# A change to a kernel

A Trainium2 kernel in raw Bass. Each change is traced through the code before it is run; then its result is given, and at the end why.

## The inputs

From the reference program:

~~~python
kernel_name = 'mk_early_fusion_embed_d1_tok_img1024_r4_a88a71'
~~~

The reference program's inputs, by name, type and shape:

~~~text
x: float32 [8, 64, 256, 4]
x_txt: int32 [8, 128]
L0_tok_Wq_w: float32 [64, 64]
L0_tok_Wq_b: float32 [64]
L0_tok_Wk_w: float32 [64, 64]
L0_tok_Wk_b: float32 [64]
L0_tok_Wv_w: float32 [64, 64]
L0_tok_Wv_b: float32 [64]
L0_tok_w_bias: float32 [256, 256]
L0_tok_out_w: float32 [256, 256]
L0_tok_out_b: float32 [256]
L0_tok_ln_g: float32 [256]
L0_tok_ln_b: float32 [256]
L0_tok_local_mask: bool [256, 256]
L0_txt_W_E: float32 [50257, 256]
L0_attn_Wq: float32 [256, 256]
L0_attn_bq: float32 [256]
L0_attn_Wk: float32 [256, 256]
L0_attn_bk: float32 [256]
L0_attn_Wv: float32 [256, 256]
L0_attn_bv: float32 [256]
L0_attn_Wo: float32 [256, 256]
L0_attn_bo: float32 [256]
L0_attn_emb_rel_k: float32 [1, 9, 16]
L0_attn_emb_rel_v: float32 [1, 9, 16]
L0_ffn_Wg: float32 [8, 256, 256]
L0_ffn_Wu: float32 [8, 256, 256]
L0_ffn_Wd: float32 [8, 256, 256]
L0_ffn_Wr: float32 [256, 8]
L0_ffn_temperature: float32 [1]
~~~

## The kernel

This version passes the check below. Parts that the changes do not touch are left out, as marked.

~~~python
from contextlib import ExitStack
import numpy as np
import concourse.bass as bass
from concourse import mybir
F32 = mybir.dt.float32
F32R = mybir.dt.float32r
BF16 = mybir.dt.bfloat16
I32 = mybir.dt.int32
U8 = mybir.dt.uint8
ALU = mybir.AluOpType
ACT = mybir.ActivationFunctionType
AX = mybir.AxisListType.X
P = 128
NB = 8
F, L, H = 64, 256, 4
E = H * F
KT = E // P
TXT = 128
T = L + TXT
TT = T // P
IT = L // P
AH, AD = 16, 16
WIN = 4
NJ = 2 * WIN + 1
NE = 8
# ... lines 26 to 28 left out
KST = SLOTS * AD
Q_PART = [0, 0, 1, 0, 2, 1]
K_PART = [0, 1, 0, 2, 0, 1]
BL = 32
WD_ = BL + 2 * WIN
ROW = WD_ * AH
BT = 64
WB = BT + 2 * WIN
ROWB = WB * AH
RJ = NJ * AH
# ... lines 39 to 43 left out
GRP = 4
PTS = 6
VC = AD + 1
EPS = 1e-5
ITEMS = AH * TT // 2
WINS = P // BL
# ... lines 50 to 61 stand in the diff
CENTER = float(np.float32(1.0 / np.e))
class Signal:
    def __init__(self, sem, n, unit=1, first=0):
        self.sem, self.n, self.unit, self.first = sem, n, unit, first
    def at(self, b, k):
        return b * (self.n * self.unit) + k * self.unit + self.first
def fusion_block(nc, a, out):
# ... lines 69 to 75 left out
    def sig(name, n, unit=1, first=0):
        return Signal(sem(name), n, unit, first)
    with ctx:
# ... lines 79 to 82 left out
        earlier = sb("earlier", [P, NE, NE])
# ... lines 84 to 87 left out
        out_w = sb("out_w", [P, KT, E])
        ln_g = sb("ln_g", [P, E])
        ln_b = sb("ln_b", [P, E])
        bv_all = sb("bv_all", [P, E])
        bo_all = sb("bo_all", [P, E])
        bq4 = sb("bq4", [P, KT])
        bk1 = sb("bk1", [P, KT])
        w_q = sb("w_q", [P, KT, E])
        w_k = sb("w_k", [P, KT, E])
        w_v = sb("w_v", [P, KT, E])
        w_o = sb("w_o", [P, KT, E])
        rel_k = sb("rel_k", [P, KT, NJ, AH])
        rel_v0 = sb("rel_v0", [P, AH, AD])
        rel_v1 = sb("rel_v1", [RJ - P, AH, AD])
        wg_hi = sb("wg_hi", [P, NE, KT, FI], F32R)
        wg_lo = sb("wg_lo", [P, NE, KT, FI], F32R)
        wu_hi = sb("wu_hi", [P, NE, KT, FI], F32R)
        wu_lo = sb("wu_lo", [P, NE, KT, FI], F32R)
        w_d = sb("w_d", [P, NE, FT, E])
        w_r = sb("w_r", [P, KT, NE])
        wr_hi = sb("wr_hi", [P, KT, NE], F32R)
        wr_lo = sb("wr_lo", [P, KT, NE], F32R)
# ... lines 110 to 112 left out
        txt_row = sb("txt_row", [P, E])
        hid = sb("hid", [P, TT, E])
# ... lines 115 to 121 left out
        o_sb = sb("o_sb", [P, AH // GRP, T])
        res = sb("res", [P, TT, E])
        x2_hi = sb("x2_hi", [P, KT, T], F32R)
        x2_lo = sb("x2_lo", [P, KT, T], F32R)
        wgt = sb("wgt", [P, TT, NE])
# ... lines 127 to 137 left out
        Z = sb("scratch", [P, ZF])
        def zone(start, *dims, rows=P):
            n = int(np.prod(dims))
            v = Z[0:rows, start:start + n]
            names = "abcd"[:len(dims)]
            if len(dims) > 1:
                v = v.rearrange(f"p ({' '.join(names)}) -> p {' '.join(names)}",
                                **{c: d for c, d in zip(names[1:], dims[1:])})
            return v
        p_t = zone(0, PTS, TT, TP)[:, :, :, PAD:PAD + T]
        ek, ekv = zone(0, IT, E), zone(512, IT, E)
        eq, dd, y_t = zone(1024, KT, L), zone(1536, KT, L), zone(2048, KT, L)
        xn = zone(4928, TT, E)
        xn_t = zone(5696, KT, T)
        qf, kf = zone(2304, KT, T), zone(3072, KT, T)
        rest = zone(4928, KT, T)
        rel_log = zone(3840, TT, RJ)
        parts = [Z[:, at:at + KT * T // 2].bitcast(BF16).rearrange("p (m t) -> p m t", m=KT)
# ... lines 156 to 163 stand in the diff
        rpair = zone(6720, TT, NE, NE)
        rpair2 = zone(6920, TT, NE, NE)
        emb_k_rows = zone(7640, NJ)
        emb_v_rows0, emb_v_rows1 = zone(7656, AD), zone(7672, AD)
        staged_w = [zone(n * NE // 2 * KT * FI, NE // 2, KT, FI) for n in range(2)]
        rel_log_b = Z[:, 4272:4272 + TT * RJ // 2].bitcast(BF16).rearrange("p (i r) -> p i r", i=TT)
        BAND_AT = ZF - TT * ROWB // 2
        band_t = Z[:, BAND_AT:ZF].bitcast(BF16).rearrange("p (i w h) -> p i w h", i=TT, h=AH)
# ... lines 172 to 177 stand in the diff
        d_band_s = nc.dram_tensor("d_band_s", [BAND], F32, kind="Internal").ap()
        d_band_w = nc.dram_tensor("d_band_w", [BAND], F32, kind="Internal").ap()
        def dram(t, offset, *dims):
            return bass.AP(tensor=t.tensor, offset=offset, ap=[list(d) for d in dims])
        loaded = [sem(f"loaded{g}") for g in range(3)]
# ... lines 183 to 214 left out
        win_done = sig("win_done", WINS * AH // 2)
        pv_done = sig("pv_done", AH // GRP)
        o_copied = sig("o_copied", AH // GRP)
        win_out = sig("win_out", 4, 16)
        relw_in = sig("relw_in", 3, 16)
# ... lines 220 to 227 stand in the diff
        res_ready = sig("res_ready", TT)
        ln3 = sig("ln3", 3 * TT)
        x2_pe, x2_hi_done, x2_lo_done = sig("x2_pe", 2), sig("x2_hi_done", 2), sig("x2_lo_done", 2)
        r_pe = sig("r_pe", 1)
        r_act = sig("r_act", 3)
        R_STEPS = 24
        r_dve = sig("r_dve", R_STEPS)
        gate_pe, up_pe = sig("gate_pe", NE * FT), sig("up_pe", NE * FT)
        silu_done = sig("silu_done", NE * FT)
        h_done = sig("h_done", NE * FT)
        down_pe = sig("down_pe", 2 * NE)
        acc_done = sig("acc_done", NE * TT, first=1)
        stored = sig("stored", 1, 16, first=16)
        units = [("gate", 0), ("up", 0), ("gate", 1), ("up", 1)]
        for e in range(NE):
            if e + 1 < NE:
                units += [("gate", 2 * e + 2), ("up", 2 * e + 2)]
            units += [("down", e, 0), ("down", e, 1)]
            if e + 1 < NE:
                units += [("gate", 2 * e + 3), ("up", 2 * e + 3)]
        after = {"up": "hidden", "down": "accumulate"}
# ... lines 249 to 251 left out
        def schedule(attention, ffn):
            left = list(units) if ffn else []
            steps = []
            late, owed = [], []
            seen = {"up": 0, "down": 0}
            def flush():
                while late:
                    steps.append(late.pop(0))
            def fill(n):
                for _ in range(min(n, len(left))):
# ... lines 262 to 268 stand in the diff
                        seen[unit[0]] += 1
# ... lines 270 to 276 stand in the diff
            for name, n in FILL_MIX:
                if name not in LATE_STEPS or ffn:
                    steps.append((name,))
                fill(n)
                if name == "mix_out" and not ffn:
                    steps.append(("prepare",))
            if not ffn:
                steps.append(("weights",))
            for n in range(ITEMS):
                steps.append(("maxima", n))
                fill(FILL_MAXIMA[n])
# ... lines 288 to 299 stand in the diff
                steps.append(("attend", n, dict(seen)))
                g, at = divmod(n - 7, 6)
                if g >= 0 and at < TT:
                    steps.append(("values", g, at, dict(seen)))
                if n >= 9 and (n - 9) % 6 == 0:
                    steps.append(("copy", (n - 9) // 6))
# ... lines 306 to 319 stand in the diff
                part = parts.get(step[0])
                if part is not None:
                    part(f if step[0] in LATE_STEPS else b, *step[1:])
            for s in schedule(True, False):
                do(s, 0, None)
# ... lines 325 to 329 left out
        def acc_of(parts):
            return TT * (parts // 2) + 2 * (parts % 2)
# ... lines 332 to 335 left out
        def _(sp):
            groups = [[
# ... lines 338 to 343 left out
                (wkv[F:F + 1, 0:F], a["L0_tok_Wk_b"].unsqueeze(0)),
                (wkv[F:F + 1, F:2 * F], a["L0_tok_Wv_b"].unsqueeze(0)),
                (wq_t[0:F, :], a["tok_wq_t"]), (wq_t[F:F + 1, :], a["L0_tok_Wq_b"].unsqueeze(0)),
# ... lines 347 to 366 left out
            for r in range(P // AD):
                groups[2].append((emb_k_rows[AD * r:AD * (r + 1)],
                                  a["L0_attn_emb_rel_k"].rearrange("o j d -> d (o j)")))
            for j in range(NJ):
                rows = slice(AH * j, AH * (j + 1)) if j < P // AH else slice(0, AH)
                at = emb_v_rows0 if j < P // AH else emb_v_rows1
                groups[2].append((at[rows], dram(emb_v, j * AD, (0, AH), (1, AD))))
            def load(g):
                assert len(groups[g]) == N_LOADS[g]
                with nc.allow_non_contiguous_dma(reason="small bias and embedding columns, once"):
                    for dst, src in groups[g]:
                        sp.dma_start(dst, src).then_inc(loaded[g], 16)
            load(0)
            def mix_in(b):
# ... lines 381 to 405 left out
            def project_rel(b):
# ... lines 407 to 412 left out
                def stack(st, base, order):
                    for n in range(SLOTS):
                        sp.dma_start(
                            st[AD * n:AD * (n + 1)],
                            d_parts[base + order[n]].rearrange("(h d) t -> d h t", d=AD)
# ... lines 418 to 423 left out
                for c in range(P // BT):
                    sp.dma_start(
                        dram(d_band_t, c * BT * ROWB, (ROWB + AH, BT), (P * ROWB, TT), (1, RJ)),
# ... lines 427 to 437 left out
                for i in range(TT):
                    sp.dma_start(
                        dram(d_band_s, LEAD + (i * P) * (ROW + AH) - WIN * ROW + WIN * AH,
                             (ROW + AH, P), (ROW, NJ), (1, AH)),
                        rel_log[:, i].rearrange("p (j h) -> p j h", j=NJ)).then_inc(rel_s_out.sem, 16)
# ... lines 443 to 452 left out
            def weights(b):
                sp.wait_ge(proj_pe.sem, proj_pe.at(b, 10))
                sp.wait_ge(consts, N_CONSTS)
                for n in range(4):
                    half = slice(n % 2 * NE // 2, (n % 2 + 1) * NE // 2)
# ... lines 458 to 461 left out
            def negate(b, half, seen):
                sp.wait_ge(neg_act.sem, neg_act.at(b, half + 1))
                sp.wait_ge(neg_dve.sem, neg_dve.at(b, half + 1))
                sp.dma_start(d_neg[half].rearrange("i h t -> h i t"), neg_max[:]
                             ).then_inc(neg_out.sem, 16)
# ... lines 467 to 473 stand in the diff
                        dram(d_band_w, LEAD + c * BPITCH, (ROW, BL), (P // BL * BPITCH, TT), (1, ROW)),
                        band_w[c * BL:(c + 1) * BL].rearrange("p i w h -> p i (w h)")
                    ).then_inc(win_out.sem, 16)
                sp.wait_ge(win_out.sem, win_out.at(b, 4))
                sp.wait_ge(pv_done.sem, pv_done.at(b, AH // GRP))
                for i in range(TT):
                    sp.dma_start(
                        rel_w[:, i].rearrange("p (j h) -> p j h", j=NJ),
                        dram(d_band_w, LEAD + (i * P) * (ROW + AH) - WIN * ROW + WIN * AH,
                             (ROW + AH, P), (ROW, NJ), (1, AH))).then_inc(relw_in.sem, 16)
            def store(f):
                sp.wait_ge(acc_done.sem, acc_done.at(f, NE * TT))
                sp.dma_start(out[f].rearrange("(i p) e -> p i e", p=P), res[:]).then_inc(stored.sem, 16)
            rounds(sp, {"mix_in": mix_in, "prepare": prepare, "project_rel": project_rel,
                        "weights": weights, "negate": negate, "turn_weights": windows_back,
# ... lines 489 to 491 left out
        def _(pe):
            def turn(dst, src, rows=P):
                return pe.transpose(dst, src, ident[0:rows, 0:rows])
            pe.wait_ge(loaded[0], 16 * N_LOADS[0])
            pe.wait_ge(ew_exp, 1)
            for si in range(IT):
                for ti in range(IT):
                    last = turn(S[:, si, ti * P:(ti + 1) * P],
                                Z[:, 1024 + ti * L + si * P:1024 + ti * L + (si + 1) * P])
                last.then_inc(ew_turned, 1)
            def mix_in(b):
# ... lines 503 to 515 left out
            def mix_sums(b):
# ... lines 517 to 519 left out
                for m in range(KT):
                    for i in range(IT):
                        mm = pe.matmul(O[:, m * L:(m + 1) * L], ek[:, i, m * P:(m + 1) * P],
# ... lines 523 to 530 left out
            def mix_out(b):
# ... lines 532 to 535 left out
                for i in range(IT):
                    for k in range(KT):
                        pe.matmul(S[:, 1, i * E:(i + 1) * E], y_t[:, k, i * P:(i + 1) * P], out_w[:, k, :],
                                  start=(k == 0), stop=False, skip_group_check=True)
                    for h in range(H):
                        mm = pe.matmul(S[:, 1, i * E + h * F:i * E + (h + 1) * F],
# ... lines 542 to 544 left out
            def turned(src, ready, steps, done, b, bank=0):
                pe.wait_ge(ready.sem, ready.at(b, steps))
                for k in range(KT):
                    for i in range(TT):
                        last = turn(S[:, bank + k, i * P:(i + 1) * P], src[:, i, k * P:(k + 1) * P])
                    last.then_inc(done.sem, 1)
            def turn_norm(b):
                turned(xn, ln2, 3 * TT, xt_pe, b)
            banks = [S[:, 2], S[:, 0], S[:, 1], O]
            def project_qk(b):
# ... lines 555 to 563 left out
            def project_rel(b):
                for i, copied in enumerate((2, 2, 4)):
                    pe.wait_ge(proj_act.sem, proj_act.at(b, copied))
                    for m in range(KT):
                        mm = pe.matmul(banks[i][:, 0:RJ], qf[:, m, i * P:(i + 1) * P],
# ... lines 569 to 571 left out
            def project_v(b):
                for i in range(TT):
                    pe.wait_ge(proj_act.sem, proj_act.at(b, 5 + i))
                    for k in range(KT):
                        mm = pe.matmul(banks[(3 + i) % 4][:, 0:E], xn_t[:, k, i * P:(i + 1) * P],
                                       w_v[:, k, :], start=(k == 0), stop=(k == KT - 1))
                    mm.then_inc(proj_pe.sem, 1)
            def maxima(b, n):
# ... lines 580 to 586 left out
                for l, (h, i) in enumerate(tiles_of(n)):
# ... lines 588 to 590 left out
                    for c in range(P // BT):
                        rows = slice(c * BT, (c + 1) * BT)
                        first, last = i * P + c * BT == 0, i * P + (c + 1) * BT == T
                        w0, w1 = (WIN if first else 0), (WB - WIN if last else WB)
# ... lines 595 to 603 left out
            def negate(b, half, seen):
                pe.wait_ge(max_done.sem, max_done.at(b, (half + 1) * ITEMS // 2))
                if seen["down"]:
                    pe.wait_ge(acc_done.sem, acc_done.at(b - 1, acc_of(seen["down"])))
                if half:
                    pe.wait_ge(neg_dve.sem, neg_dve.at(b, half))
                for i in range(TT):
                    last = turn(S[0:AH // 2, 5, i * P:(i + 1) * P],
                                maxima_sb[:, i, half * AH // 2:(half + 1) * AH // 2])
                last.then_inc(neg_pe.sem, 1)
            def negated(b, half):
                pe.wait_ge(neg_dve.sem, neg_dve.at(b, half + 1))
            def attend(b, n, seen):
# ... lines 617 to 621 left out
                if n == 2:
                    pe.wait_ge(neg_dve.sem, neg_dve.at(b, 2))
                    if seen["down"]:
                        pe.wait_ge(acc_done.sem, acc_done.at(b - 1, acc_of(seen["down"])))
                if n >= 3:
                    pe.wait_ge(exp_done.sem, exp_done.at(b, n - 2))
                for l, (h, i) in enumerate(tiles_of(n)):
# ... lines 629 to 631 left out
            def values(b, g, i, seen):
                if i == 0:
# ... lines 634 to 636 left out
                    elif seen["up"]:
                        pe.wait_ge(h_done.sem, h_done.at(b - 1, seen["up"]))
                for l in range(GRP):
                    h = GRP * g + l
                    mm = pe.matmul(S[32 * l:32 * l + VC, 6 + g % 2, 0:T], v_one[:, i, h, :],
                                   p_t[:, h % PTS, i, :], start=(i == 0), stop=(i == TT - 1),
# ... lines 643 to 677 stand in the diff
                for i in range(TT):
                    dst = D[:, i // 2, (i % 2) * E:(i % 2 + 1) * E]
                    for k in range(KT):
                        mm = pe.matmul(dst, attn_t[:, k, i * P:(i + 1) * P], w_o[:, k, :],
                                       start=(k == 0), stop=(k == KT - 1))
                    mm.then_inc(wo_pe.sem, 1)
            def turn_x2(b):
                turned(xn2, ln3, 3 * TT, x2_pe, b, 6)
            def router(b):
# ... lines 687 to 689 left out
                for i in range(TT):
                    n = 0
                    for xs, ws in ((x2_hi, wr_hi), (x2_hi, wr_lo), (x2_lo, wr_hi)):
                        for k in range(KT):
                            mm = pe.matmul(S[:, 5, i * NE:(i + 1) * NE], xs[:, k, i * P:(i + 1) * P],
# ... lines 695 to 697 left out
            def hidden_tile(f, n, dst, hi, lo, done, free):
# ... lines 699 to 702 left out
                for ws, xs in ((hi, x2_hi), (hi, x2_lo), (lo, x2_hi)):
                    for k in range(KT):
                        mm = pe.matmul(dst[:, 0:T], ws[:, e, k, m * P:(m + 1) * P], xs[:, k, :],
# ... lines 706 to 708 left out
            def gate(f, n):
                hidden_tile(f, n, G, wg_hi, wg_lo, gate_pe, silu_done)
            def up(f, n):
                hidden_tile(f, n, U, wu_hi, wu_lo, up_pe, h_done)
            def down(f, e, part):
# ... lines 714 to 717 left out
                if e:
                    pe.wait_ge(acc_done.sem, acc_done.at(f, acc_of(2 * e - 1 + part)))
                for i in ((0, 1), (2,))[part]:
                    for m in range(FT):
                        mm = pe.matmul(D[:, i // 2, (i % 2) * E:(i % 2 + 1) * E],
                                       hT[:, (FT * e + m) % 3, i * P:(i + 1) * P], w_d[:, e, m, :],
                                       start=(m == 0), stop=(m == FT - 1))
                mm.then_inc(down_pe.sem, 1)
            rounds(pe, {"mix_in": mix_in, "mix_sums": mix_sums, "mix_out": mix_out,
# ... lines 727 to 733 stand in the diff
        def _(act):
            act.wait_ge(wb_masked, 1)
            nc.scalar.activation(zone(1024, IT, L), zone(0, IT, L), ACT.Exp).then_inc(ew_exp, 1)
            act.wait_ge(ew_turned, IT)
            nc.scalar.activation(ew_t[:], S[:, 0:IT, 0:L], ACT.Copy).then_inc(ew_ready, 1)
            def mix_in(b):
# ... lines 740 to 747 left out
            def prepare(b):
                act.wait_ge(loaded[2], 16 * N_LOADS[2])
                nc.scalar.activation(bq4[:], bq4[:], ACT.Copy, scale=AD ** -0.5).then_inc(consts, 1)
                nc.scalar.activation(wr_hi[:], w_r[:], ACT.Copy).then_inc(wr_high, 1)
            def turn_norm(b):
                if not later(b):
                    act.wait_ge(consts, N_CONSTS)
                for k in range(KT):
                    act.wait_ge(xt_pe.sem, xt_pe.at(b, k + 1))
                    nc.scalar.activation(xn_t[:, k], S[:, k, 0:T], ACT.Copy).then_inc(xt_act.sem, 1)
            banks = [S[:, 2], S[:, 0], S[:, 1], O]
            def project_qk(b):
                for n in range(4):
                    act.wait_ge(proj_pe.sem, proj_pe.at(b, n + 1))
                    dst, bias, scale = (qf, bq4, AD ** -0.5) if n < 2 else (kf, bk1, 1.0)
                    nc.scalar.activation(dst[:, n % 2], banks[n][:, 0:T], ACT.Identity,
                                         bias=bias[:, n % 2:n % 2 + 1], scale=scale
                                         ).then_inc(proj_act.sem, 1)
                    if n == 1:
                        act.wait_ge(proj_act.sem, proj_act.at(b, 2))
                        nc.scalar.activation(parts[0], qf, ACT.Copy).then_inc(proj_act.sem, 1)
            def project_rel(b):
                for i in range(TT):
                    act.wait_ge(proj_pe.sem, proj_pe.at(b, 5 + i))
                    nc.scalar.activation(rel_log[:, i], banks[i][:, 0:RJ], ACT.Copy
                                         ).then_inc(proj_act.sem, 1)
                act.wait_ge(proj_act.sem, proj_act.at(b, 5))
                nc.scalar.activation(parts[3], kf, ACT.Copy).then_inc(proj_act.sem, 1)
                act.wait_ge(proj_act.sem, proj_act.at(b, 8))
                nc.scalar.activation(rel_log_b, rel_log, ACT.Copy).then_inc(proj_act.sem, 1)
            def weights(b):
                for n in range(4):
                    hi = (wg_hi, wu_hi)[n // 2]
                    act.wait_ge(gu_loaded[n], 16)
                    nc.scalar.activation(hi[:, n % 2 * NE // 2:(n % 2 + 1) * NE // 2], staged_w[n % 2],
                                         ACT.Copy).then_inc(gu_high, 1)
            def negate(b, half, seen):
# ... lines 785 to 789 left out
                nc.scalar.activation(neg_max[:, 0], S[0:AH // 2, 5, 0:T], ACT.Copy, scale=-1.0
                                     ).then_inc(neg_act.sem, 1)
            def attend(b, n, seen):
# ... lines 793 to 796 left out
                if h >= PTS and n % 3 == 0:
                    act.wait_ge(pv_done.sem, pv_done.at(b, (h - PTS) // GRP + 1))
                    act.wait_ge(win_done.sem, win_done.at(b, WINS * ((h - PTS) // 2 + 1)))
                s0 = h % PTS
                dst = p_t[:, s0:s0 + 2, i, :] if h2 > h else p_t[:, s0, 0:2, :]
                c0 = 2 * (n % 3)
                nc.scalar.activation(dst, S[:, c0:c0 + 2, PAD:PAD + T], ACT.Exp).then_inc(exp_done.sem, 1)
# ... lines 804 to 814 stand in the diff
                    nc.scalar.activation(attn_t[:, k], S[:, k, 0:T], ACT.Copy).then_inc(at_act.sem, 1)
            def turn_x2(b):
                for k in range(KT):
                    act.wait_ge(x2_pe.sem, x2_pe.at(b, k + 1))
                    nc.scalar.activation(x2_hi[:, k], S[:, 6 + k, 0:T], ACT.Copy).then_inc(x2_hi_done.sem, 1)
            def router(b):
                act.wait_ge(r_pe.sem, r_pe.at(b, 1))
                nc.scalar.activation(rt[0], S[:, 5, 0:TT * NE].rearrange("p (i e) -> p i e", i=TT),
                                     ACT.Exp, scale=neg_temp[:]).then_inc(r_act.sem, 1)
                act.wait_ge(r_dve.sem, r_dve.at(b, R_DIST))
                nc.scalar.activation(rt[4], rt[3], ACT.Exp, scale=-1.0 / 0.1).then_inc(r_act.sem, 1)
                nc.scalar.activation(rt[5], rt[3], ACT.Exp, scale=-1.0 / 0.3).then_inc(r_act.sem, 1)
            def gate(f, n):
# ... lines 828 to 831 left out
            rounds(act, {"mix_in": mix_in, "prepare": prepare, "turn_norm": turn_norm,
                         "project_qk": project_qk, "project_rel": project_rel, "weights": weights,
                         "negate": negate, "attend": attend, "copy": copy, "turn_weights": turn_weights,
                         "turn_attn": turn_attn, "turn_x2": turn_x2, "router": router, "gate": gate})
        @block.vector
        def _(dve):
# ... lines 838 to 840 left out
            dve.memset(spare[:, 3:4], 0.0).then_inc(acc_done.sem, 1)
            dve.wait_ge(loaded[0], 16 * N_LOADS[0])
            dve.tensor_copy(zone(1024, IT, L), Z[:, 512:640].bitcast(U8).rearrange("p (i s) -> p i s", i=IT)
                            ).then_inc(mask_float, 1)
            dve.wait_ge(mask_float, 1)
            dve.tensor_tensor(zone(0, IT, L), zone(0, IT, L), zone(1024, IT, L), ALU.mult
# ... lines 847 to 858 left out
            def norm(b, sg, rooted, src, dst, tiles):
                dve.wait_ge(rooted.sem, rooted.at(b, 2))
                for i in range(tiles):
                    dve.tensor_scalar(dst(i), src(i), mv[:, i, 0:1], rstd[:, i:i + 1], ALU.subtract,
                                      ALU.mult).then_inc(sg.sem, 1)
            def mix_in(b):
                for i in range(IT):
                    dve.wait_ge(mix_act.sem, mix_act.at(b, i + 1))
                    dve.tensor_tensor(ekv[:, i].rearrange("p (h d) -> p h d", h=H),
                                      ek[:, i].rearrange("p (h d) -> p h d", h=H),
                                      S[:, i].rearrange("p (h c) -> p h c", h=H)[:, :, F:2 * F],
                                      ALU.mult).then_inc(mix_dve.sem, 1)
            def mix_sums(b):
                dve.wait_ge(mix_act.sem, mix_act.at(b, 3))
                dve.wait_ge(mix_pe.sem, mix_pe.at(b, 4))
                dve.scalar_tensor_tensor(dd.rearrange("p m t -> p (m t)"), eq.rearrange("p m t -> p (m t)"),
                                         1.0, O[:, 0:KT * L], ALU.add, ALU.mult).then_inc(mix_dve.sem, 1)
                dve.wait_ge(mix_dve.sem, mix_dve.at(b, 3))
                dve.reciprocal(dd, dd).then_inc(mix_dve.sem, 1)
                dve.wait_ge(mix_pe.sem, mix_pe.at(b, 5))
                dve.wait_ge(mix_dve.sem, mix_dve.at(b, 4))
                dve.tensor_tensor(y_t.rearrange("p m t -> p (m t)"), S[:, 0, 0:KT * L],
                                  dd.rearrange("p m t -> p (m t)"), ALU.mult).then_inc(mix_dve.sem, 1)
            def mixed(i):
                return S[:, 1, i * E:(i + 1) * E]
            def mix_out(b):
                dve.wait_ge(mix_pe.sem, mix_pe.at(b, 7))
                stats(b, mix_dve, 5, mixed, IT)
            def mix_norm(b):
                norm(b, mix_dve, mix_root, mixed, lambda i: hid[:, i], IT)
            def prepare(b):
                dve.wait_ge(loaded[2], 16 * N_LOADS[2])
                for m in range(KT):
                    dve.tensor_tensor(rel_k[:, m], emb_k_rows.unsqueeze(2).broadcast_to([P, NJ, AH]),
                                      head_of_row[:, m].unsqueeze(1).broadcast_to([P, NJ, AH]), ALU.mult
                                      ).then_inc(consts, 1)
                for dst, rows, n in ((rel_v0, emb_v_rows0, P), (rel_v1, emb_v_rows1, RJ - P)):
                    dve.tensor_tensor(dst[:], rows[0:n].unsqueeze(1).broadcast_to([n, AH, AD]),
                                      head_of_rel[0:n].unsqueeze(2).broadcast_to([n, AH, AD]), ALU.mult
                                      ).then_inc(consts, 1)
                dve.reciprocal(neg_temp[:], neg_temp[:]).then_inc(temp_inverse, 1)
                dve.wait_ge(temp_inverse, 1)
                dve.tensor_scalar(neg_temp[:], neg_temp[:], -1.0, None, ALU.mult).then_inc(consts, 1)
# ... lines 902 to 905 left out
            def norm_stats(b):
                dve.wait_ge(hid_ready.sem, hid_ready.at(b, 5))
                stats(b, ln2, 0, lambda i: hid[:, i], TT)
            def turn_norm(b):
                norm(b, ln2, ln2_root, lambda i: hid[:, i], lambda i: xn[:, i], TT)
            banks = [O, S[:, 2], S[:, 0]]
            def project_rel(b):
                for n, (src, p3) in enumerate(((qf, parts[0:3]), (kf, parts[3:6]))):
# ... lines 914 to 922 left out
            def project_v(b):
                for i in range(TT):
                    dve.wait_ge(proj_pe.sem, proj_pe.at(b, 8 + i))
                    dve.tensor_tensor(v_one[:, i, :, 0:AD],
                                      banks[i][:, 0:E].rearrange("p (h d) -> p h d", h=AH),
                                      bv_all[:].rearrange("p (h d) -> p h d", h=AH), ALU.add
                                      ).then_inc(v_done.sem, 1)
            def maxima(b, n):
                dve.wait_ge(max_pe.sem, max_pe.at(b, n + 1))
                (h, i), (h2, _) = tiles_of(n)
                dst = maxima_sb[:, i, h:h + 2] if h2 > h else maxima_sb[:, 0:2, h]
                c0 = 2 * (n % 2)
                dve.tensor_reduce(dst, S[:, c0:c0 + 2, PAD:PAD + T], AX, ALU.max).then_inc(max_done.sem, 1)
            def negate(b, half, seen):
                dve.wait_ge(neg_act.sem, neg_act.at(b, half + 1))
                dve.scalar_tensor_tensor(neg_max[:, 1], S[0:AH // 2, 5, 0:T], -1.0, neg_max[:, 0],
                                         ALU.mult, ALU.subtract).then_inc(neg_dve.sem, 1)
            def attend(b, n, seen):
# ... lines 941 to 944 left out
                for c in range(P // BL):
                    rows = slice(c * BL, (c + 1) * BL)
                    at = 2 * (n % 3) * 512 + PAD + i * P + c * BL - WIN
                    win = bass.AP(tensor=S, offset=S[rows].offset + at,
                                  ap=[[S[rows].ap[0][0], BL], [512 if h2 > h else 512 + P, 2], [1, WD_]])
# ... lines 950 to 968 stand in the diff
                for i in range(TT):
                    dve.wait_ge(wo_pe.sem, wo_pe.at(b, max(i + 1, 2)))
                    src = D[:, i // 2, (i % 2) * E:(i % 2 + 1) * E]
                    dve.tensor_tensor(res[:, i], src, hid[:, i], ALU.add).then_inc(res_ready.sem, 1)
                dve.wait_ge(res_ready.sem, res_ready.at(b, TT))
                stats(b, ln3, 0, lambda i: res[:, i], TT)
            def turn_x2(b):
# ... lines 976 to 980 left out
            def stepper(b, k):
                def step(ins):
                    k[0] += 1
                    ins.then_inc(r_dve.sem, 1)
                    dve.wait_ge(r_dve.sem, r_dve.at(b, k[0]))
                return step
            ex, inh, zone_, dist, w, fb, rank, fbw = rt[0:8]
            def router(b):
                k = [0]
                step = stepper(b, k)
                dve.wait_ge(r_act.sem, r_act.at(b, 1))
                step(dve.tensor_scalar(inh, ex, 1.0, None, ALU.add))
                step(dve.reciprocal(inh, inh))
                step(dve.tensor_scalar(dist, inh, CENTER, None, ALU.subtract))
                step(dve.scalar_tensor_tensor(dist, dist, -1.0, dist, ALU.mult, ALU.max))
# ... lines 996 to 1010 stand in the diff
                step(dve.tensor_tensor(rpair, other, own, ALU.is_equal))
                step(dve.tensor_tensor(rpair, rpair, low, ALU.mult))
# ... lines 1013 to 1018 stand in the diff
                step(dve.reciprocal(rt[8][:, :, 0], rt[8][:, :, 0]))
                step(dve.tensor_tensor(fbw, fbw, each(rt[8][:, :, 0]), ALU.mult))
                dve.memset(spare[:, 0:1], 0.0)
                step(dve.copy_predicated(w, each(rsum.bitcast(I32)), fbw))
                step(dve.tensor_reduce(rt[8][:, :, 1], w, AX, ALU.add))
                step(dve.tensor_scalar(rt[8][:, :, 1], rt[8][:, :, 1], 1e-8, None, ALU.max))
                step(dve.reciprocal(rt[8][:, :, 1], rt[8][:, :, 1]))
                step(dve.tensor_tensor(wgt[:], w, each(rt[8][:, :, 1]), ALU.mult))
                assert k[0] == R_STEPS
            def hidden(f, n):
# ... lines 1029 to 1032 left out
                dve.tensor_tensor(hT[:, n % 3], silu[:], U[:, 0:T], ALU.mult).then_inc(h_done.sem, 1)
            def accumulate(f, e, part):
                dve.wait_ge(down_pe.sem, down_pe.at(f, 2 * e + part + 1))
                if e and part == 0:
                    dve.wait_ge(acc_done.sem, acc_done.at(f, TT * e))
                for i in ((0, 1), (2,))[part]:
                    dve.scalar_tensor_tensor(res[:, i], D[:, i // 2, (i % 2) * E:(i % 2 + 1) * E],
                                             wgt[:, i, e:e + 1], res[:, i], ALU.mult, ALU.add
                                             ).then_inc(acc_done.sem, 1)
# ... lines 1042 to 1049 stand in the diff
            for n, (dst, value) in enumerate(((one, 1.0), (eps, EPS), (neg_half, -0.5),
                                              (root_e, float(E) ** 0.5))):
                nc.gpsimd.memset(dst[:], value).then_inc(pool_consts, 1)
            nc.gpsimd.memset(v_one[:], 1.0).then_inc(pool_consts, 1)
            nc.gpsimd.memset(Z[:, NE * KT * FI:4928], 0.0).then_inc(pool_consts, 1)
# ... lines 1055 to 1057 left out
            def root(b, stats, steps, done, tiles):
                pool.wait_ge(stats.sem, stats.at(b, steps))
                nc.gpsimd.tensor_tensor(rstd[:, 0:tiles], mv[:, 0:tiles, 1], eps[:].broadcast_to([P, tiles]),
                                        ALU.add).then_inc(done.sem, 1)
                pool.wait_ge(done.sem, done.at(b, 1))
                nc.gpsimd.tensor_tensor(rstd[:, 0:tiles], rstd[:, 0:tiles],
                                        neg_half[:].broadcast_to([P, tiles]), ALU.pow
                                        ).then_inc(done.sem, 1)
            def mix_in(b):
# ... lines 1067 to 1069 left out
                nc.gpsimd.tensor_tensor(spare[:, 1:2], one[:], one[:], ALU.mult)
# ... lines 1071 to 1073 left out
            def mix_sums(b):
# ... lines 1075 to 1077 left out
                nc.gpsimd.tensor_tensor(hid[:, IT], txt_row[:], root_e[:].broadcast_to([P, E]), ALU.mult
                                        ).then_inc(hid_ready.sem, 1)
            def mix_out(b):
                root(b, mix_dve, 5 + 2 * IT, mix_root, IT)
            def mix_norm(b):
                if not later(b):
                    pool.wait_ge(loaded[1], 16 * N_LOADS[1])
                for i in range(IT):
                    pool.wait_ge(mix_dve.sem, mix_dve.at(b, 5 + 2 * IT + 1 + i))
                    nc.gpsimd.tensor_tensor(hid[:, i], hid[:, i], ln_g[:], ALU.mult).then_inc(hid_ready.sem, 1)
                    pool.wait_ge(hid_ready.sem, hid_ready.at(b, 2 + 2 * i))
                    nc.gpsimd.tensor_tensor(hid[:, i], hid[:, i], ln_b[:], ALU.add).then_inc(hid_ready.sem, 1)
            def norm_stats(b):
                root(b, ln2, 2 * TT, ln2_root, TT)
            def project_rel(b):
# ... lines 1093 to 1095 left out
                nc.gpsimd.tensor_tensor(hid[:], hid[:], bo_all[:].unsqueeze(1).broadcast_to([P, TT, E]),
                                        ALU.add).then_inc(hid_bo.sem, 1)
            def weights(b):
                for n in range(4):
                    hi, lo = ((wg_hi, wg_lo), (wu_hi, wu_lo))[n // 2]
                    half = slice(n % 2 * NE // 2, (n % 2 + 1) * NE // 2)
# ... lines 1102 to 1105 left out
            def attend(b, n, seen):
# ... lines 1107 to 1115 left out
                for c in range(P // BL):
                    rows = slice(c * BL, (c + 1) * BL)
                    if c or pair:
                        pool.wait_ge(win_done.sem, win_done.at(b, WINS * pair + c))
# ... lines 1120 to 1127 left out
                    ).then_inc(win_done.sem, 1)
            def residual(b):
# ... lines 1130 to 1162 left out
~~~

## The check

Each version is built for the chip and then run in the instruction-level simulator with its race detector on. The run must end, and the outputs must be finite and agree with the reference within bounds. A version can fail by a data race, a semaphore race, a deadlock, NaN or inf, wrong values, a read of memory that it has not written, or a refusal by the build. The simulator fills memory that was never written with NaN and refuses most reads of bytes that still belong to an earlier tile. The race detector takes semaphore waits and drains, with what follows from them, as order. Queue order serves between TensorE's matmuls and transposes, except in the row-tile case below; on another engine it does not order a compute instruction's write after an earlier compute instruction's read, whatever the distance. It also counts as data races, when nothing orders them, two engines on one PSUM bank and 32-partition quadrant, reads included; two matmuls from different row tiles of one tiling mode into one bank and quadrant; and two Pool instructions in which different Q7 cores both read or both write the same 16 partitions, the cores being counted from each operand's start partition. A wait on an engine's compute instruction covers its earlier compute instructions. Most reads of SBUF or PSUM bytes last written under another tensor's name are refused, padding included.

## Change 1, to the kernel above

~~~diff
--- before.py
+++ after.py
@@ -50,12 +50,12 @@
 N_LOADS = (9, 4, 13 + P // AD + NJ)
 N_ZERO = 7
 N_CONSTS = 8
-FILL_MIX = [("residual", 0), ("mix_in", 0), ("turn_x2", 0), ("mix_sums", 0), ("router", 1), ("mix_out", 2),
-            ("router_rest", 2), ("mix_norm", 3), ("norm_stats", 2), ("turn_norm", 2), ("project_qk", 2),
-            ("project_rel", 1), ("project_v", 11)]
+FILL_MIX = [("residual", 0), ("mix_in", 0), ("turn_x2", 0), ("mix_sums", 0), ("router", 1), ("mix_out", 1),
+            ("router_zone", 1), ("mix_norm", 1), ("router_rank", 1), ("norm_stats", 1), ("router_pick", 1),
+            ("turn_norm", 2), ("project_qk", 2), ("project_rel", 1), ("project_v", 11)]
 FILL_MAXIMA = [1, 1, 0] * 8
 FILL_NEGATE = 4
-FILL_OUT = [("turn_outputs", 2), ("turn_weights", 3), ("rel_values", 5), ("turn_attn", 0)]
+FILL_OUT = [("turn_outputs", 2), ("turn_weights", 3), ("rel_values", 2), ("turn_attn", 3)]
 R_DIST = 4
 ZONE_LO = float(np.float32(0.5 - np.log(4.0 / 3.0)))
 ZONE_HI = 0.5
@@ -156,8 +156,8 @@
                  for at in range(0, 6 * KT * T // 2, KT * T // 2)]
         rel_w = zone(0, TT, RJ)
         rwt0, rwt1 = zone(512, T), zone(896, T, rows=RJ - P)
-        attn, attn_t = zone(1280, TT, E), zone(4800, KT, T)
-        rden = zone(2048, TT, AH)
+        attn, rden = zone(5568, TT, E), zone(6336, TT, AH)
+        attn_t = zone(4800, KT, T)
         xn2 = zone(5600, TT, E)
         rt = [zone(6400 + 32 * i, TT, NE) for i in range(9)]
         rsum = zone(6700, TT)
@@ -172,6 +172,7 @@
         S = ps("S", [P, 8, 512])
         O, G, U = S[:, 3], S[:, 6], S[:, 7]
         D = S[:, 4:6]
+        REL_TILES = ((2, S[:, 5, 0:E]), (0, O[:, 0:E]), (1, O[:, E:2 * E]))
         d_parts = nc.dram_tensor("d_parts", [6, E, T], BF16, kind="Internal").ap()
         d_neg = nc.dram_tensor("d_neg", [2, 2, AH // 2, T], BF16, kind="Internal").ap()
         d_band_t = nc.dram_tensor("d_band_t", [T * ROWB], BF16, kind="Internal").ap()
@@ -220,8 +221,7 @@
         rw_pe, rw_act = sig("rw_pe", 2), sig("rw_act", 2)
         ot_pe = sig("ot_pe", TT)
         or_pe = sig("or_pe", TT)
-        att_dve = sig("att_dve", 3 * TT)
-        att_mid = sig("att_mid", TT)
+        att_dve = sig("att_dve", 3 * TT + 1)
         at_pe, at_act = sig("at_pe", 2), sig("at_act", 2)
         wo_pe = sig("wo_pe", TT)
         hid_bo = sig("hid_bo", 1)
@@ -262,7 +262,7 @@
                     unit = left.pop(0)
                     flush()
                     if owed and unit[0] == "down" and unit[2]:
-                        steps.append(("negated", owed.pop()))
+                        steps.append(owed.pop())
                     steps.append(unit)
                     if unit[0] in after:
                         late.append((after[unit[0]],) + unit[1:])
@@ -270,7 +270,7 @@
             if not attention:
                 steps += [("residual",), ("turn_x2",), ("router",)]
                 fill(3)
-                steps += [("router_rest",)]
+                steps += [("router_zone",), ("router_rank",), ("router_pick",)]
                 fill(len(left))
                 flush()
                 return steps + [("store",)]
@@ -288,12 +288,12 @@
                 if n == ITEMS // 2 + 1:
                     flush()
                     steps.append(("negate", 0, dict(seen)))
-                    owed.append(0)
+                    owed.append(("negated", 0))
             if not ffn:
                 steps.append(("weights_ready",))
             flush()
             steps.append(("negate", 1, dict(seen)))
-            owed[:] = [1]
+            owed[:] = [("negated", 1)]
             fill(FILL_NEGATE)
             flush()
             for n in range(ITEMS):
@@ -306,14 +306,19 @@
             last = AH // GRP - 1
             steps += [("values", last, i, dict(seen)) for i in range(TT)] + [("copy", last)]
             for name, n in FILL_OUT:
-                steps.append((name,))
+                if name == "turn_weights":
+                    flush()
+                    steps.append((name, dict(seen)))
+                    owed[:] = [("weights_turned",)]
+                else:
+                    steps.append((name,))
                 fill(n)
             fill(len(left))
             flush()
             if ffn:
                 steps.append(("store",))
             return steps
-        LATE_STEPS = ("residual", "turn_x2", "router", "router_rest", "gate", "up", "down", "hidden",
+        LATE_STEPS = ("residual", "turn_x2", "router", "router_zone", "router_rank", "router_pick", "gate", "up", "down", "hidden",
                       "accumulate", "store")
         def rounds(engine, parts):
             def do(step, b, f):
@@ -467,7 +472,7 @@
                 sp.wait_ge(neg_out.sem, neg_out.at(b, half + 1))
                 sp.dma_start(q_st[KST:KST + 2, half * AH // 2:(half + 1) * AH // 2], d_neg[half]
                              ).then_inc(neg_in[half].sem, 16)
-            def windows_back(b):
+            def windows_back(b, seen):
                 sp.wait_ge(win_done.sem, win_done.at(b, WINS * AH // 2))
                 for c in range(P // BL):
                     sp.dma_start(
@@ -643,35 +648,33 @@
                                    skip_group_check=True)
                 if i == TT - 1:
                     mm.then_inc(pv_done.sem, 1)
-            def turn_weights(b):
-                pe.wait_ge(relw_in.sem, relw_in.at(b, TT))
-                for i in range(TT):
-                    last = turn(O[:, i * P:(i + 1) * P], rel_w[:, i, 0:P])
-                last.then_inc(rw_pe.sem, 1)
-                for i in range(TT):
-                    last = turn(S[0:RJ - P, 0, i * P:(i + 1) * P], rel_w[:, i, P:RJ])
-                last.then_inc(rw_pe.sem, 1)
             def turn_outputs(b):
                 pe.wait_ge(o_copied.sem, o_copied.at(b, AH // GRP))
-                for i in (1, 2):
+                for i in range(TT):
                     for g in range(AH // GRP):
                         last = turn(S[:, i, g * P:(g + 1) * P], o_sb[:, g, i * P:(i + 1) * P])
                     last.then_inc(ot_pe.sem, 1)
+            def turn_weights(b, seen):
+                pe.wait_ge(att_dve.sem, att_dve.at(b, 2 * TT + 1))
+                for i in range(TT):
+                    last = turn(O[:, i * P:(i + 1) * P], rel_w[:, i, 0:P])
+                last.then_inc(rw_pe.sem, 1)
+                if seen["down"]:
+                    pe.wait_ge(acc_done.sem, acc_done.at(b - 1, acc_of(seen["down"])))
+                for i in range(TT):
+                    last = turn(S[0:RJ - P, 5, i * P:(i + 1) * P], rel_w[:, i, P:RJ])
+                last.then_inc(rw_pe.sem, 1)
+            def weights_turned(b):
+                pe.wait_ge(att_dve.sem, att_dve.at(b, 2 * TT + 2))
             def rel_values(b):
                 pe.wait_ge(rw_act.sem, rw_act.at(b, 2))
-                for g in range(AH // GRP):
-                    last = turn(S[:, 0, g * P:(g + 1) * P], o_sb[:, g, 0:P])
-                last.then_inc(ot_pe.sem, 1)
-                for n, i in enumerate((1, 2, 0)):
-                    if n:
-                        pe.wait_ge(att_dve.sem, att_dve.at(b, 3 * (n - 1) + 1))
-                    pe.matmul(O[:, 0:E], rwt0[:, i * P:(i + 1) * P],
-                              rel_v0[:].rearrange("p h d -> p (h d)"), start=True, stop=False)
-                    pe.matmul(O[:, 0:E], rwt1[:, i * P:(i + 1) * P],
-                              rel_v1[:].rearrange("p h d -> p (h d)"), start=False, stop=True
-                              ).then_inc(or_pe.sem, 1)
+                for i, dst in REL_TILES:
+                    pe.matmul(dst, rwt0[:, i * P:(i + 1) * P], rel_v0[:].rearrange("p h d -> p (h d)"),
+                              start=True, stop=False)
+                    pe.matmul(dst, rwt1[:, i * P:(i + 1) * P], rel_v1[:].rearrange("p h d -> p (h d)"),
+                              start=False, stop=True).then_inc(or_pe.sem, 1)
             def turn_attn(b):
-                turned(attn, att_dve, 3 * TT, at_pe, b)
+                turned(attn, att_dve, 3 * TT + 1, at_pe, b)
             def residual(b):
                 pe.wait_ge(at_act.sem, at_act.at(b, 2))
                 pe.wait_ge(acc_done.sem, acc_done.at(b - 1, NE * TT))
@@ -727,7 +730,7 @@
                         "turn_norm": turn_norm, "project_qk": project_qk, "project_rel": project_rel,
                         "project_v": project_v, "maxima": maxima, "weights_ready": weights_ready, "negate": negate,
                         "negated": negated, "attend": attend, "values": values, "turn_weights": turn_weights,
-                        "turn_outputs": turn_outputs, "rel_values": rel_values, "turn_attn": turn_attn,
+                        "weights_turned": weights_turned, "turn_outputs": turn_outputs, "rel_values": rel_values, "turn_attn": turn_attn,
                         "residual": residual, "turn_x2": turn_x2, "router": router, "gate": gate,
                         "up": up, "down": down})
         @block.scalar
@@ -804,11 +807,11 @@
             def copy(b, g):
                 act.wait_ge(pv_done.sem, pv_done.at(b, g + 1))
                 nc.scalar.activation(o_sb[:, g], S[:, 6 + g % 2, 0:T], ACT.Copy).then_inc(o_copied.sem, 1)
-            def turn_weights(b):
+            def turn_weights(b, seen):
                 act.wait_ge(rw_pe.sem, rw_pe.at(b, 1))
                 nc.scalar.activation(rwt0, O[:, 0:T], ACT.Copy).then_inc(rw_act.sem, 1)
                 act.wait_ge(rw_pe.sem, rw_pe.at(b, 2))
-                nc.scalar.activation(rwt1, S[0:RJ - P, 0, 0:T], ACT.Copy).then_inc(rw_act.sem, 1)
+                nc.scalar.activation(rwt1, S[0:RJ - P, 5, 0:T], ACT.Copy).then_inc(rw_act.sem, 1)
             def turn_attn(b):
                 for k in range(KT):
                     act.wait_ge(at_pe.sem, at_pe.at(b, k + 1))
@@ -950,19 +953,24 @@
                     band = (band_s[rows, i, :, h:h + 2].rearrange("p w h -> p h w") if h2 > h
                             else band_s[rows, 0:2, :, h])
                     dve.tensor_tensor(win, win, band, ALU.add).then_inc(sc_add.sem, 1)
+            def turn_outputs(b):
+                for i in range(TT):
+                    dve.wait_ge(ot_pe.sem, ot_pe.at(b, i + 1))
+                    heads = S[:, i].rearrange("p (h d) -> p h d", h=AH)
+                    dve.reciprocal(rden[:, i], heads[:, :, AD]).then_inc(att_dve.sem, 1)
+                    dve.wait_ge(att_dve.sem, att_dve.at(b, 2 * i + 1))
+                    dve.tensor_tensor(attn[:, i].rearrange("p (h d) -> p h d", h=AH), heads[:, :, 0:AD],
+                                      rden[:, i].unsqueeze(2).broadcast_to([P, AH, AD]), ALU.mult
+                                      ).then_inc(att_dve.sem, 1)
+            def turn_weights(b, seen):
+                dve.wait_ge(relw_in.sem, relw_in.at(b, TT))
+                by_j = rel_w.rearrange("p i (j h) -> p i j h", j=NJ)
+                dve.tensor_tensor(by_j, by_j, rden.unsqueeze(2).broadcast_to([P, TT, NJ, AH]), ALU.mult
+                                  ).then_inc(att_dve.sem, 1)
             def rel_values(b):
-                for n, i in enumerate((1, 2, 0)):
-                    dve.wait_ge(or_pe.sem, or_pe.at(b, n + 1))
-                    dve.wait_ge(ot_pe.sem, ot_pe.at(b, n + 1))
-                    heads = S[:, i].rearrange("p (h d) -> p h d", h=AH)
-                    dve.tensor_copy(attn[:, i], O[:, 0:E]).then_inc(att_dve.sem, 1)
-                    dve.reciprocal(rden[:, i], heads[:, :, AD]).then_inc(att_dve.sem, 1)
-                    dve.wait_ge(att_dve.sem, att_dve.at(b, 3 * n + 2))
-                    av = attn[:, i].rearrange("p (h d) -> p h d", h=AH)
-                    dve.tensor_tensor(av, av, heads[:, :, 0:AD], ALU.add).then_inc(att_mid.sem, 1)
-                    dve.wait_ge(att_mid.sem, att_mid.at(b, n + 1))
-                    dve.tensor_tensor(av, av, rden[:, i].unsqueeze(2).broadcast_to([P, AH, AD]), ALU.mult
-                                      ).then_inc(att_dve.sem, 1)
+                for n, (i, rel) in enumerate(REL_TILES):
+                    dve.wait_ge(or_pe.sem, or_pe.at(b, 1 if n == 0 else TT))
+                    dve.tensor_tensor(attn[:, i], attn[:, i], rel, ALU.add).then_inc(att_dve.sem, 1)
             def residual(b):
                 dve.wait_ge(stored.sem, stored.at(b - 1, 1))
                 dve.wait_ge(hid_bo.sem, hid_bo.at(b, 1))
@@ -996,15 +1004,16 @@
                 assert k[0] == R_DIST
                 step(dve.tensor_scalar(zone_, inh, ZONE_HI, None, ALU.is_le))
                 step(dve.scalar_tensor_tensor(zone_, inh, ZONE_LO, zone_, ALU.is_ge, ALU.mult))
-            def router_rest(b):
-                k = [R_DIST + 2]
-                step = stepper(b, k)
-                def each(x):
-                    return x.unsqueeze(2).broadcast_to([P, TT, NE])
+            def each(x):
+                return x.unsqueeze(2).broadcast_to([P, TT, NE])
+            def router_zone(b):
+                step = stepper(b, [R_DIST + 2])
                 dve.wait_ge(r_act.sem, r_act.at(b, 3))
                 step(dve.tensor_tensor(w, w, zone_, ALU.mult))
                 step(dve.tensor_reduce(rsum, w, AX, ALU.add))
                 step(dve.tensor_scalar(rsum, rsum, 1e-8, None, ALU.is_lt))
+            def router_rank(b):
+                step = stepper(b, [R_DIST + 5])
                 other = fb.unsqueeze(2).broadcast_to([P, TT, NE, NE])
                 own = fb.unsqueeze(3).broadcast_to([P, TT, NE, NE])
                 low = earlier[:].unsqueeze(1).broadcast_to([P, TT, NE, NE])
@@ -1013,6 +1022,9 @@
                 step(dve.tensor_tensor(rpair2, other, own, ALU.is_gt))
                 step(dve.tensor_tensor(rpair, rpair, rpair2, ALU.add))
                 step(dve.tensor_reduce(rank, rpair, AX, ALU.add))
+            def router_pick(b):
+                k = [R_DIST + 10]
+                step = stepper(b, k)
                 step(dve.scalar_tensor_tensor(fbw, rank, 2.0, fb, ALU.is_lt, ALU.mult))
                 step(dve.tensor_reduce(rt[8][:, :, 0], fbw, AX, ALU.add))
                 step(dve.tensor_scalar(rt[8][:, :, 0], rt[8][:, :, 0], 1e-8, None, ALU.max))
@@ -1042,8 +1054,10 @@
             rounds(dve, {"mix_in": mix_in, "mix_sums": mix_sums, "mix_out": mix_out, "mix_norm": mix_norm,
                          "prepare": prepare, "norm_stats": norm_stats, "turn_norm": turn_norm,
                          "project_rel": project_rel, "project_v": project_v, "maxima": maxima,
-                         "negate": negate, "attend": attend, "rel_values": rel_values, "residual": residual,
-                         "turn_x2": turn_x2, "router": router, "router_rest": router_rest,
+                         "negate": negate, "attend": attend, "turn_outputs": turn_outputs,
+                         "turn_weights": turn_weights, "rel_values": rel_values, "residual": residual,
+                         "turn_x2": turn_x2, "router": router, "router_zone": router_zone,
+                         "router_rank": router_rank, "router_pick": router_pick,
                          "hidden": hidden, "accumulate": accumulate})
         @block.gpsimd
         def _(pool):
~~~

### Trace

1. The hunks, in order.
   - Fill tables: `router_rest` becomes `router_zone`, `router_rank` and `router_pick`. `FILL_MIX` and `FILL_OUT` get new counts.
   - Zones: `attn` moves to 5568..6336 and `rden` to 6336..6384. `attn_t` stays at 4800..5568.
   - `REL_TILES` names bank 5 and two halves of bank 3.
   - `att_dve` now has 3*3+1 = 10 steps per round, and `att_mid` goes.
   - `fill` appends `owed.pop()` itself. The owed entries are whole steps, and `turn_weights` sets `owed[:] = [("weights_turned",)]`.
   - SP: `windows_back` takes `seen`.
   - PE: all output transposes sit in `turn_outputs`, `turn_weights` uses banks 3 and 5, and `weights_turned` and `rel_values` are new or rewritten.
   - ACT: `rwt1` is read from bank 5.
   - DVE: new `turn_outputs` and `turn_weights`, a rewritten `rel_values`, and the router split.

2. Router split: do the step numbers still meet? `router` ends at 6, zone runs 7 to 9 from `[R_DIST + 2]`, and rank runs from 9 in five steps to 14. Pick starts at `[R_DIST + 10]` = 14. The part of its body that is printed has ten steps, reaching 24 = `R_STEPS`. The counts meet.

3. Is `rt` overwritten before `router_pick`? ACT's `turn_norm` writes `xn_t` at 5696..6464, which covers `rt[0]` and `rt[1]`. It waits on `xt_pe`, which PE raises after `ln2` reaches 3*TT. The DVE produces the last three of those increments in `turn_norm`, after `router_pick` in its stream, and each router step waits on its own increment. That closes it.

4. Does an accumulate need `wgt` before `router_pick`? The units filled are gate 0, up 0, gate 1, up 1, gate 2 and up 2, one after each step from `router` to `norm_stats`. `down(0,0)` follows `router_pick`. Its accumulate is flushed later still, so `wgt` is ready.

5. `att_dve` by hand, for round b.
   - DVE `turn_outputs`: one reciprocal and one multiply for each of three tiles, giving 1 to 6. The inner waits are 1, 3 and 5, each on the reciprocal just issued.
   - DVE `turn_weights`: one increment, giving 7. PE `turn_weights` waits for `2 * TT + 1` = 7, which matches.
   - DVE `rel_values`: 8, 9 and 10. PE `turn_attn` waits for 10, which matches.
   - `weights_turned` waits for `2 * TT + 2` = 8, which is the first add of DVE `rel_values`.

6. What does the eighth increment itself need? DVE `rel_values` with n = 0 first runs `dve.wait_ge(or_pe.sem, or_pe.at(b, 1 if n == 0 else TT))`, so it needs one `or_pe`. Only PE `rel_values` raises `or_pe`, after its two matmuls into `S[:, 5, 0:E]`. So `weights_turned` must stand after `rel_values` in the PE stream. Does the schedule place it there?

7. The unit list: four units, then six for each of e = 0..6, then two for e = 7, making 48. For e = 6, indices 40 to 45 are gate 14, up 14, down(6,0), down(6,1), gate 15 and up 15. Indices 46 and 47 are down(7,0) and down(7,1).

8. How many are consumed before `FILL_OUT`?
   - `FILL_MIX`: 1+1+1+1+1+1+1+2+2+1+11 = 23.
   - `FILL_MAXIMA`: `[1, 1, 0] * 8` = 16 over ITEMS = 24.
   - `FILL_NEGATE`: 4, total 43. The printed attend loop fills nothing.
   - Five units are left, indices 43 to 47. The old tables gave 26+16+4 = 46, leaving two.

9. The tail of a round with `ffn`.
   - `turn_outputs` fills two. Before down(6,1) it pops `("negated", 1)`, whose wait was already met by attend n = 2. Then gate 15.
   - `turn_weights`: flush, then the step with `seen["down"]` = 14. `acc_of(14)` = 21 and the accumulates of e = 0..6 number 21, all queued on DVE earlier. Owed becomes `weights_turned`.
   - Its fill takes three: up 15, down(7,0), down(7,1). For the last, `if owed and unit[0] == "down" and unit[2]` holds, so `("weights_turned",)` is appended before down(7,1).
   - Only then is `("rel_values",)` appended.

10. PE therefore runs: `turn_weights`, up 15, down(7,0), `weights_turned`, down(7,1), `rel_values`. At `weights_turned` it waits for `att_dve` = 10b + 8. DVE has raised 10b + 7, runs the hidden step and accumulate(7,0), and stops in `rel_values` on `or_pe`. PE cannot issue the matmul that raises it while it waits. Nothing else increments either semaphore in printed code. It is a cycle.

11. Is `weights_turned` dropped on PE? It is in the PE parts table and not in `LATE_STEPS`, so it is called with b. Round 0 has no units, so `owed` is never consumed and that round gets through. The first overlapped round stops.

12. ACT and bank 5: ACT reads `rwt1` from bank 5 after `rw_pe` = 2, and PE `rel_values` waits for `rw_act` = 2 before writing bank 5. The bank is ordered there.

13. The moved `attn`: `p_t` spans at least 0..6912, so 5568..6384 lies in its last slots, which last held heads 10 and 11. ACT's waits on `win_done` imply that Pool reads `p_t`. At h = 14 the wait covers only pairs 0 to 4. DVE `turn_outputs` follows `o_copied` and `pv_done`, with no printed wait for pair 5. The old adds came after `relw_in`, which followed every `win_done`. The Pool reads (1107 to 1115 and 1120 to 1127) and DVE waits (941 to 944) are left out, so a race is possible but not established.

14. Weighing: the cycle of step 10 follows from printed lines alone and occurs on every schedule in the first round that overlaps the feed-forward work. The race of step 13 would come a round earlier but rests on unseen lines. The forecast is a deadlock: PE in `weights_turned` waits for an add that itself waits for PE's later `rel_values`.

Verdict before the run: it deadlocks (chance of passing: 3 in 100).

### Result

The version failed with a data race.

~~~text
RaceCondition: Single-core race (core 0)
WRITE(scratch) without proper synchronization with prior op READ(scratch) which is Pool instruction #49, but this WRITE is only synchronized with Pool instructions through #48.
Prior Instruction I-3759 :  PL TensorTensor wait:S[win_done]>=20 out=[dt.float32@band_w_set+10:[[1920, 32], [1, 2], [16, 120]]] in=[dt.float32@scratch_set+4704:[[8192, 32], [1176, 2], [520, 3], [1, 40]], dt.float32@one_set:[[1, 32], [0, 2], [0, 3], [0, 40]]] op=AluOpType.mult  update:S[win_done]++1
Current Instruction I-2793 : DVE TensorTensor wait:S[att_dve]>=1 out=[dt.float32@scratch_set+5568:[[8192, 128], [1, 256]]] in=[dt.float32@S_set:[[4096, 128], [32, 16], [1, 16]], dt.float32@scratch_set+6336:[[8192, 128], [1, 16], [0, 16]]] op=AluOpType.mult  update:S[att_dve]++1
~~~

## Trying a fix

Step 13: the DVE write of attn at 5568 meets Pool's pair-5 read (wait win_done>=20) of slots at 4704 and 5880. It has to wait for all 32 win_done increments. The cycle of step 10 is mended too, by moving one unit behind rel_values.

~~~diff
--- before.py
+++ after.py
@@ -56,5 +56,5 @@
 FILL_MAXIMA = [1, 1, 0] * 8
 FILL_NEGATE = 4
-FILL_OUT = [("turn_outputs", 2), ("turn_weights", 3), ("rel_values", 2), ("turn_attn", 3)]
+FILL_OUT = [("turn_outputs", 2), ("turn_weights", 2), ("rel_values", 2), ("turn_attn", 3)]
 R_DIST = 4
 ZONE_LO = float(np.float32(0.5 - np.log(4.0 / 3.0)))
@@ -955,4 +955,5 @@
                     dve.tensor_tensor(win, win, band, ALU.add).then_inc(sc_add.sem, 1)
             def turn_outputs(b):
+                dve.wait_ge(win_done.sem, win_done.at(b, WINS * AH // 2))
                 for i in range(TT):
                     dve.wait_ge(ot_pe.sem, ot_pe.at(b, i + 1))
~~~

The new wait orders every Pool window read before attn and rden. With two units after turn_weights, up 15 and down(7,0) precede rel_values; weights_turned and down(7,1) follow it, so the eighth att_dve step can arrive, and bank 5 is free. Accumulate(7,1) still precedes the next residual. The remaining risk is a fault in the shifted fill counts or in left-out lines, which the round-0 race could have hidden. Chance of passing: 85 in 100.

The patched version passed the check.

The run confirms that the patched version is ordered; it was not run on a chip. The wait cures the race but adds more order than needed. "It has to wait for all 32 win_done increments" is false: 24 cover pair 5, and the later pairs' slots end at 4704, below `attn`. Overlap with their windows is given up. The count change also moves down(7,1) behind `rel_values`; no run tested either edit alone.

## Why change 1 failed

Between two engines, a write must be ordered after the last reader of its bytes by waits or drains, or by what follows from them, by the rule that the check states. Before the change, `attn` was written after `or_pe`, behind `rw_act`, `rw_pe`, `relw_in` and SP's wait for every window. The Trainium skill's big-picture page calls unsynchronised access by parallel engines a real hazard, so a chip could put attention outputs into `band_w` (not run).

The trace in hindsight. Step 13 found the right place but closed it as "possible but not established", and step 14 then ranked the deadlock first. The assumption was that an unseen wait might cover pair 5.

The printed code already pointed the other way. ACT waits on `win_done` before reusing a slot, which suggests that Pool reads `p_t`. The last such wait stops at 20, the moved write lost the `relw_in` chain, and no printed wait between `copy` and DVE `turn_outputs` mentions `win_done`. The missing order is in round 0, where no feed-forward units run, whereas the cycle of step 10 needs an overlapped round, so the race is met first.

The counts of steps 7 to 10 hold on recount: 23+16+4 = 43 units, five left, `weights_turned` before `rel_values` on PE. That deadlock was not run by itself. In the patched version `turn_weights` fills two units, so `weights_turned` follows `rel_values`, and the run ended.

To carry over. When a buffer moves onto a reused ring or its first write moves earlier, find the last reader of the bytes it covers and check that a wait, directly or through a chain, reaches that reader's count, not just the ring's last reuse wait. When a race and a deadlock are found, rank the race first if it is in the earlier round.
